# Two transformer blocks, mixture-of-experts then ternary feed-forward, with quantised output

A Trainium2 kernel in raw Bass, and a series of changes to it. Each change is traced through the code, then its result is given.

The kernel runs eight batches through two blocks in a software pipeline: a first pass, a `Fori` loop of `STEADY` = 6 passes, a last and a final pass, with block 1 working one batch behind block 0. Every engine walks the same list of stages from `ORDERS` and does its own part of each. Weights for the q/k projections and the eight experts' gate and up projections arrive in two alternating `raw` buffers and are split by the scalar and vector engines into a high and a low part. Matmul results of the stages in `BANKED` go through `RING` = 3 PSUM banks, and `take` waits for the count that the bank's previous reader raises. Explicit semaphores, with counts computed from the batch index, order all engines and DMAs.

## The inputs

The reference program's inputs, by name, type and shape:

~~~text
L0_attn_qkv: float32 [8, 256, 256]
L0_attn_in_proj: float32 [768, 256]
L0_attn_in_proj_bias: float32 [768]
L0_attn_out_w: float32 [256, 256]
L0_attn_out_b: float32 [256]
L0_attn_alibi_slopes: float32 [16]
L0_ffn_Wg: float32 [8, 256, 256]
L0_ffn_Wu: float32 [8, 256, 256]
L0_ffn_Wd: float32 [8, 256, 256]
L0_ffn_Wr: float32 [256, 8]
L0_ffn_temperature: float32 [1]
L1_attn_Wq: float32 [16, 256, 16]
L1_attn_bq: float32 [16, 16]
L1_attn_Wk: float32 [16, 256, 16]
L1_attn_bk: float32 [16, 16]
L1_attn_Wv: float32 [16, 256, 16]
L1_attn_bv: float32 [16, 16]
L1_attn_Wo: float32 [256, 256]
L1_attn_bo: float32 [256]
L1_ffn_W1: float32 [1024, 256]
L1_ffn_b1: float32 [1024]
L1_ffn_W2: float32 [256, 1024]
L1_ffn_b2: float32 [256]
~~~

## The kernel

This version passes the check below. Parts that the changes do not touch are left out, as marked.

~~~python
from contextlib import ExitStack
import numpy as np
import concourse.bass as bass
from concourse import mybir
F32 = mybir.dt.float32
F16 = mybir.dt.float16
BF16 = mybir.dt.bfloat16
I32 = mybir.dt.int32
ALU = mybir.AluOpType
ACT = mybir.ActivationFunctionType
AX = mybir.AxisListType
R_MAX = bass.bass_isa.ReduceOp.max
R_ADD = bass.bass_isa.ReduceOp.add
P = 128
B, S, D = 8, 256, 256
H, C = 16, 16
NT = S // P
NK = D // P
E, F = 8, 256
NF = F // P
HID = 1024
NH = HID // P
PAD = 32
G4 = P // PAD
SPLITS = 6
KR = SPLITS * C
EPS = 1e-5
CLAMP = 1e-10
MASKED = -1e30
BIG = 3e38
WSCALE = 16.0
GOLD_C = 1.0 / np.e
GOLD_LO = 0.5 - np.log(4.0 / 3.0)
GOLD_HI = 0.5
QMAX = 7.0
ROUND = 1.5 * 2.0 ** 23
BANKED = {"tr0", "q0", "k0", "v0", "gate", "up", "down", "op0",
          "tr1", "w1", "q1", "k1", "v1", "w2", "op1"}
RING = 3
def with_heads(order, last):
    out = []
    for item in order:
        if isinstance(item, int):
            out.append(("score", item, 0))
            first = order[[isinstance(x, int) for x in order].index(True)]
            if item - 1 >= first:
                out.append(("norm", item - 1, 0))
            if item - 2 >= first:
                out.append(("turn", item - 2, 0))
                if (item - 2) % G4 == G4 - 1:
                    out.append(("value", (item - 2) // G4, 0))
        elif item == "flush_a":
            out += [("norm", last, 0), ("turn", last - 1, 0)]
        elif item == "flush_b":
            out += [("turn", last, 0), ("value", last // G4, 0)]
        else:
            out.append(item)
    return out
def front(d):
    return {n: (n, 0, d) for n in ("ln0a", "ln0b", "tr0", "q0", "k0", "r0", "m0", "l0", "xe")} | \
           {"v0a": ("v0", 0, d), "v0b": ("v0", 1, d)}
def main_stage(name, arg=0):
    return (name, arg, 0)
def block1(name, arg=0):
    return (name, arg, -1)
def first_pass():
    f, g = front(0), front(1)
    gate, up, down = ([main_stage(n, e) for e in range(E)] for n in ("gate", "up", "down"))
    sp = [("split", i, 0) for i in range(2 + E)]
    order = [("setup", 0, 0), f["ln0a"], ("setup", 2, 0), sp[0], f["ln0b"], f["tr0"], sp[1], f["q0"], f["k0"], f["xe"], f["r0"], f["v0a"], f["m0"],
             f["v0b"], f["l0"], ("setup", 1, 0), main_stage("rt1"), sp[2], gate[0], up[0], main_stage("rt2"), sp[3], gate[1], up[1],
             16, down[0], 17, sp[4], gate[2], 18, up[2], 19, down[1], 20, sp[5], gate[3], 21, up[3], 22, down[2], 23,
             sp[6], gate[4], 24, up[4], 25, down[3], 26, ("tern", 0, 0), sp[7], gate[5], 27, up[5], 28, down[4], 29,
             sp[8], gate[6], 30, up[6], g["ln0a"], 31, down[5], sp[9], ("tern", 1, 0), gate[7], "flush_a", g["ln0b"], up[7], "flush_b", g["tr0"],
             down[6], g["q0"], g["k0"], g["r0"], g["v0a"], g["m0"], g["v0b"], g["l0"], g["xe"], down[7],
             main_stage("op0")]
    return with_heads(order, 31)
def steady_pass(with_front):
    g = front(1)
    gate, up, down = ([main_stage(n, e) for e in range(E)] for n in ("gate", "up", "down"))
    w1 = [block1("w1", a) for a in range(NH // 2)]
    order = [block1("ln1a"), main_stage("rt1"), 0, gate[0], block1("ln1b"), 1, up[0], main_stage("rt2"), 2, block1("tr1"),
             3, gate[1], block1("q1"), block1("k1"), 4, up[1], block1("r1"), 5, down[0], block1("m1"), block1("v1"),
             6, block1("l1"), 7, *w1, gate[2], up[2], down[1], 8, 9, gate[3], 10, 11, up[3], 12, 13, down[2], 14, 15,
             gate[4], 16, up[4], 17, down[3], block1("w2", 0), 18, block1("w2", 1), 19, gate[5], main_stage("op0"), 20, up[5], 21, down[4],
             g["ln0a"], 22, g["ln0b"], 23, gate[6], g["tr0"], 24, up[6], g["q0"], g["k0"], 25, down[5], g["r0"], g["v0a"], 26,
             g["m0"], g["v0b"], 27, gate[7], g["l0"], 28, up[7], g["xe"], 29, down[6], 30, 31, "flush_a", down[7], "flush_b",
             block1("op1", 0), block1("op1", 1)]
    if not with_front:
# ... lines 90 to 92 left out
def final_pass():
    w1 = [block1("w1", a) for a in range(NH // 2)]
    order = [block1("ln1a"), block1("ln1b"), block1("tr1"), block1("q1"), block1("k1"), block1("r1"), block1("v1"), block1("m1"), block1("l1"),
             *w1, 0, block1("w2", 0), 1, block1("w2", 1), *range(2, 16), "flush_a", "flush_b", block1("op1", 0), block1("op1", 1)]
    return with_heads(order, 15)
def uses(order):
    return sum(s[0] in BANKED for s in order)
ORDERS = {"first": first_pass(), "steady": steady_pass(True), "last": steady_pass(False), "final": final_pass()}
USES_STEADY = uses(ORDERS["steady"])
assert USES_STEADY % RING == 0
ROUNDS = USES_STEADY // RING
STEADY = B - 2
USES_BEFORE = {"first": 0, "steady": uses(ORDERS["first"]), "last": uses(ORDERS["first"]) + USES_STEADY * STEADY}
USES_BEFORE["final"] = USES_BEFORE["last"] + uses(ORDERS["last"])
PASS_OF = {"first": 0, "steady": 1, "last": B - 1, "final": B}
ACC_STEPS = E + 1
class Index:
    def __init__(self, reg, off):
        self.reg, self.off = reg, off
    def plus(self, d):
        return Index(self.reg, self.off + d)
    def at(self, per, extra=0):
        v = self.off * per + extra
        return v if self.reg is None else self.reg * per + v
class Stage:
    def __init__(self, kind, step, it):
        self.name, self.arg, d = step
        self.kind, self.it, self.n = kind, it, it.plus(d)
        self.bank = self.filled = self.before = self.place = None
def stages(kind, it):
    out, users, place = [], [None] * RING, 0
    use = USES_BEFORE[kind]
# ... lines 125 to 136 left out
def head_block(st):
    return {"first": 0, "final": 1}.get(st.kind, st.arg // H)
def group_block(st):
    return {"first": 0, "final": 1}.get(st.kind, st.arg // (H // G4))
def batch_of(st, block):
    return st.it if block == 0 else st.it.plus(-1)
def heads_before(st, extra=0):
    return st.it.at(2 * H, st.arg - H + extra)
def groups_before(st, extra=0):
    return st.it.at(2 * H // G4, st.arg - H // G4 + extra)
def groups_of_block(st, block):
    end = 2 * H // G4 if (block == 1) != (st.kind in ("first", "final")) else H // G4
    return st.it.at(2 * H // G4, end - H // G4)
def wait(eng, sem, value):
    if not (isinstance(value, int) and value <= 0):
        eng.wait_ge(sem, value)
def settle(eng, passed):
    eng.sem_inc(passed, 1)
def run_passes(eng, do, before_block1):
    for st in stages("first", Index(None, 0)):
        do(st)
    before_block1()
    with eng.Fori(0, STEADY) as j:
        for st in stages("steady", Index(j, 1)):
            do(st)
    for st in stages("last", Index(None, B - 1)):
        do(st)
    for st in stages("final", Index(None, B)):
        do(st)
def two_blocks(nc, x, wqk0, bqk0, wv0, vb0, wo0, ob0, slopes, wg, wu, wd, temp,
               wqk1, bqk1, wv1, vb1, wo1, ob1, w1t, b1c, w2t, b2, out):
    with ExitStack() as ctx:
        def sb(name, shape, dt=F32):
            return ctx.enter_context(nc.sbuf_tensor(name, shape, dt))
        def sem(name):
            return ctx.enter_context(nc.semaphore(name))
        score_ps = [ctx.enter_context(nc.psum_tensor(f"score_ps{i}", [P, 512], F32)) for i in range(2)]
        turn_ps = [ctx.enter_context(nc.psum_tensor(f"turn_ps{i}", [P, 512], F32)) for i in range(2)]
        value_ps = ctx.enter_context(nc.psum_tensor("value_ps", [P, 512], F32))
        gen_ps = [ctx.enter_context(nc.psum_tensor(f"gen_ps{i}", [P, 512], F32)) for i in range(RING)]
# ... lines 177 to 256 left out
        scr = [[nc.dram_tensor(f"scr_{n}{l}", (SPLITS, C * H, S), BF16).ap() for n in "qk"] for l in range(2)]
        y_dram = nc.dram_tensor("y_dram", (B * NT, P, D), F32).ap()
        x2_dram = nc.dram_tensor("x2_dram", (B * NT, P, D), F32).ap()
# ... lines 260 to 324 left out
        RT = 25
        TERN = 10
        NC = 11
        POOL_IDENT, POOL_BEFORE, POOL_BIAS1, POOL_REL, POOL_WO, POOL_MH, POOL_PT = 2, 4, 6, 7, 9, 10, 11
        SET_V0, SET_HALF, SET_BQ, SET_REL, SET_BIAS0 = 1, 3, 5, 6, 6 + H
        def read_by(st):
            n, a, l = st.n, st.arg, int(st.name[-1]) if st.name[-1] in "01" else None
            return {
                "tr": lambda: (s_xl[l], n.at(1, 1)),
                "q": lambda: (s_ph[l], n.at(8, 4)),
                "k": lambda: (s_ph[l], n.at(8, 8)),
                "v": lambda: (s_v[l], n.at(NT, a + 1 if l == 0 else NT)),
                "gate": lambda: (s_ga, n.at(E, a + 1)),
                "up": lambda: (s_h0, n.at(E, a + 1)),
                "down": lambda: (s_acc, n.at(NT * ACC_STEPS, NT * st.place + NT)),
                "w1": lambda: (s_h1, n.at(NH, 2 * a + 2)),
                "w2": lambda: (s_y, n.at(NT, a + 1)),
                "op": lambda: (s_x2, n.at(NT, a + 1)) if l else (s_acc, n.at(NT * ACC_STEPS, NT * st.place + NT)),
            }[st.name if st.name in ("w1", "w2") else st.name.rstrip("01")]()
        block = ctx.enter_context(nc.Block())
        @block.sync
        def _(sp):
            def load_x(n):
                wait(sp, s_xl[0], n.at(1))
                if n.reg is not None:
                    settle(sp, s_sp)
                sp.dma_start(x0[:], x_tiles[:, bass.ds(n.at(NT), NT), :]).then_inc(s_x, 16)
            def load_raw(i):
                if i >= 2:
                    wait(sp, s_lo, i - 1)
                dst = raw[i % 2]
                if i in (0, E + 1):
                    sp.dma_start(dst.rearrange("p (k n) -> p k n", k=NK),
                                 (wqk0, wqk1)[i // E].rearrange("(k p) n -> p k n", p=P)).then_inc(s_raw[i % 2], 16)
                else:
                    d = dst.rearrange("p (m k f) -> p m k f", m=2, k=NK)
                    for m, w in enumerate((wg, wu)):
                        sp.dma_start(d[:, m], w[i - 1].rearrange("(k p) f -> p k f", p=P)).then_inc(s_raw[i % 2], 16)
            def store_parts(l, n):
                wait(sp, s_pl[l], n.at(1, 1))
                flat = parts[:].rearrange("p a s m n -> p a s (m n)")
                for a, (lo, hi) in enumerate(((0, 3), (3, 5), (5, 6))):
                    sp.dma_start(scr[l][0][lo:hi].rearrange("s (p m) n -> p s (m n)", p=P),
                                 flat[:, 0, 0:hi - lo]).then_inc(s_scr[l], 16)
                    sp.dma_start(scr[l][1][lo:hi].rearrange("s (p m) n -> p s (m n)", p=P),
                                 flat[:, 1, a:a + 1].broadcast_to([P, hi - lo, 2 * S])).then_inc(s_scr[l], 16)
            def load_stack(l, n, it, u):
                wait(sp, s_scr[l], n.at(96, 96))
                if n.reg is not None:
                    settle(sp, s_sp)
                wait(sp, s_sc, it.at(2 * H, 8 * (u - 1) - H))
                half = slice(8 * (u % 2), 8 * (u % 2) + 8)
                for src, dst in zip(scr[l], (q_stack, k_stack)):
                    sp.dma_start(dst[u % 2][:], src.rearrange("s (c h) n -> (s c) h n", h=H)[:, half, :])\
                      .then_inc(s_stack[u % 2], 16)
# ... lines 380 to 434 left out
        def _(pool):
            pool.memset(ident[:], 0.0).then_inc(s_pool, 1)
            pool.wait_ge(s_pool, 1)
            pool.affine_select(out=ident[:], in_=ident[:], compare_op=ALU.not_equal, fill=1.0, base=0,
                               pattern=[[-1, P]], channel_multiplier=1).then_inc(s_pool, 1)
            pool.memset(before[:], 1.0).then_inc(s_pool, 1)
            pool.wait_ge(s_pool, 3)
            pool.affine_select(out=before[:], in_=before[:], compare_op=ALU.is_gt, fill=0.0, base=0,
                               pattern=[[1, E], [-1, E]], channel_multiplier=0).then_inc(s_pool, 1)
            pool.memset(bias1[:], 0.0).then_inc(s_pool, 1)
            pool.wait_ge(s_pool, 5)
            pool.affine_select(out=bias1[:, P:S], in_=bias1[:, P:S], compare_op=ALU.is_ge, fill=MASKED, base=0,
                               pattern=[[-1, P]], channel_multiplier=1).then_inc(s_pool, 1)
            pool.iota(rel_i, pattern=[[1, S]], base=-P, channel_multiplier=-1).then_inc(s_pool, 1)
            for l in range(2):
                pool.memset(wo_sb[l][:], 0.0).then_inc(s_pool, 1)
            pool.memset(minus_half[:], -0.5).then_inc(s_pool, 1)
            pool.memset(pt[:, :, 0:P], CLAMP).then_inc(s_pool, 1)
            pool.wait_ge(s_pool, POOL_PT)
            for t in range(NF * 2):
                pool.dma_start(wd_sb[:, 2 * t:2 * t + 2], wd[2 * t:2 * t + 2].rearrange("e (k p) d -> p e k d", p=P))\
                    .then_inc(s_wd, 16)
            for l, w in enumerate((wo0, wo1)):
                for j in range(G4):
                    pool.dma_start(wo_sb[l][PAD * j:PAD * j + C, :, :],
                                   w.rearrange("(g j c) d -> j c g d", j=G4, c=C)[j]).then_inc(s_wo, 16)
            pool.dma_start(w1_raw.rearrange("p (k n) -> p k n", k=NK),
                           w1t.rearrange("(k p) n -> p k n", p=P)).then_inc(s_w1, 16)
            pool.dma_start(w2_raw.rearrange("p (a n) -> p a n", a=NH),
                           w2t.rearrange("(a p) n -> p a n", p=P)).then_inc(s_w1, 16)
            def do(st):
                n, name = st.n, st.name
                if name in ("ln0a", "ln1a"):
                    l = int(name[2])
                    src = (x0, acc)[l]
                    wait(pool, s_st[l], n.at(5, 5))
                    pool.tensor_tensor(rstd[l][:], var[l][:], minus_half[:], ALU.pow).then_inc(s_rstd[l], 1)
                    if st.kind == "first":
                        pool.wait_ge(s_c, 16 * NC)
                    if l == 0:
                        wait(pool, s_x, n.at(16, 16))
                        wait(pool, s_acc, n.at(NT * ACC_STEPS, NT - NT * ACC_STEPS))
                    else:
                        wait(pool, s_x2, n.at(NT))
                    for t in range(NT):
                        pool.tensor_tensor(xb[l][:, t], src[:, t], ob[l][:], ALU.add).then_inc(s_xb[l], 1)
                if name == "xe":
                    wait(pool, s_xl[0], n.at(1, 1))
                    wait(pool, s_acc, n.at(NT * ACC_STEPS, -NT))
                    if st.kind == "steady":
                        settle(pool, s_gps)
                    pool.tensor_copy(xe_hi[:].bitcast(I32), xt_hi[0][:].bitcast(I32)).then_inc(s_xe, 1)
                    pool.tensor_copy(xe_lo[:].bitcast(I32), xt_lo[0][:].bitcast(I32)).then_inc(s_xe, 1)
                if name == "tern":
                    i = st.arg
                    pool.wait_ge(s_t, TERN * i + 1)
                    pool.partition_all_reduce(t_amax[:, i:i + 1], t_max[:, i:i + 1], P, R_MAX).then_inc(s_tp, 1)
                    pool.wait_ge(s_t, TERN * i + 7)
                    pool.partition_all_reduce(t_tot[:, i], t_sum[:, i], P, R_ADD).then_inc(s_tp, 1)
                    if i == 1:
                        pool.wait_ge(s_lo, 2 + E)
                        pool.wait_ge(s_hi, 2 + E)
                        pool.memset(v_sb[1][:], 0.0).then_inc(s_v1z, 1)
            run_passes(pool, do, lambda: None)
            pool.wait_ge(s_q, 1)
            pool.partition_all_reduce(yred[:, 1:2], yred[:, 0:1], P, R_MAX).then_inc(s_qp, 1)
        @block.scalar
        def _(act):
# ... lines 503 to 508 left out
            for dst, src in small:
                act.dma_start(dst, src).then_inc(s_c, 16)
            act.wait_ge(s_c, 16 * len(small))
            assert NC == len(small)
            def do(st):
                n, name, b = st.n, st.name, st.bank
                g = gen_ps[b] if b is not None else None
                if name == "split":
                    i = st.arg
                    act.wait_ge(s_raw[i % 2], 16 * sum(1 if a in (0, E + 1) else 2 for a in range(i % 2, i + 1, 2)))
                    hi = qk_hi[i // E][:].rearrange("p k n -> p (k n)") if i in (0, E + 1) else \
                        gu_hi[:, i - 1].rearrange("p m k f -> p (m k f)")
                    act.activation(hi, raw[i % 2], ACT.Copy, scale=WSCALE).then_inc(s_hi, 1)
                if name in ("tr0", "tr1"):
                    l = int(name[2])
                    wait(act, full[b], st.filled)
                    if l == 1:
                        wait(act, s_v[1], n.at(NT))
                    act.activation(xt[l][:].rearrange("p k s -> p (k s)"), g[:, :], ACT.Copy).then_inc(s_xh[l], 1)
                    if l == 0:
                        wait(act, s_xe, n.at(2))
                    act.activation(xt_hi[l][:].rearrange("p k s -> p (k s)"), g[:, :], ACT.Copy).then_inc(s_xh[l], 1)
                if name in ("q0", "k0", "q1", "k1"):
                    l, a = int(name[1]), "qk".index(name[0])
                    if n.reg is None and n.off == 0 and l == 0 and a == 0:
                        act.wait_ge(s_set, SET_BQ)
                    if a == 0:
                        if l == 0:
# ... lines 537 to 553 left out
                if name == "v0":
                    t = st.arg
                    if t == 0 and n.reg is None and n.off == 0:
                        act.wait_ge(s_set, SET_HALF)
                    wait(act, full[b], st.filled)
                    if t == 0:
# ... lines 560 to 565 left out
                if name == "gate":
# ... lines 567 to 569 left out
                    else:
                        wait(act, s_ga, n.at(E, st.arg))
                    act.activation(tanh_sb[:], g[:, :], ACT.Tanh, scale=0.5 / WSCALE).then_inc(s_tg, 1)
                if name == "w1":
                    if st.arg == 0:
# ... lines 575 to 602 left out
            def before_block1():
                act.wait_ge(s_t, 2 * TERN)
                act.wait_ge(s_v1z, 1)
# ... lines 606 to 614 left out
        def _(pe):
            def take(st):
                if st.before is not None:
                    wait(pe, *read_by(st.before))
                elif st.kind != "first":
                    wait(pe, s_acc, st.it.at(NT * ACC_STEPS))
                    wait(pe, s_x2, st.it.at(NT, -NT))
                return gen_ps[st.bank]
            def do(st):
                n, name = st.n, st.name
                first = n.reg is None and n.off == 0
                if name in ("tr0", "tr1"):
                    l = int(name[2])
                    src = (x0, acc)[l]
                    if first and l == 0:
                        pe.wait_ge(s_pool, POOL_IDENT)
                    wait(pe, s_xn[l], n.at(NT, NT))
                    g = take(st)
# ... lines 633 to 636 left out
                if name in ("q0", "k0", "q1", "k1"):
                    l, a = int(name[1]), "qk".index(name[0])
                    if first and l == 0 and a == 0:
                        pe.wait_ge(s_lo, 1)
                    wait(pe, s_xl[l], n.at(1, 1))
                    g = take(st)
# ... lines 643 to 657 left out
                        for k in range(NK):
                            last = pe.matmul(o, xt[l][:, k, P * t:P * t + P], wv_sb[l][:, k, :],
                                             start=(k == 0), stop=(k == NK - 1))
                    last.then_inc(full[st.bank], 1)
                if name in ("gate", "up"):
                    m = ("gate", "up").index(name)
                    if st.arg == 0 and m == 0:
                        wait(pe, s_xe, n.at(2, 2))
                    if first and m == 0:
                        pe.wait_ge(s_lo, 2 + st.arg)
                    g = take(st)
                    for f in range(NF):
                        cols = slice(P * f, P * f + P)
                        terms = [(w, xx, k) for w, xx in ((gu_hi, xe_hi), (gu_hi, xe_lo), (gu_lo, xe_hi)) for k in range(NK)]
                        for i, (w, xx, k) in enumerate(terms):
                            last = pe.matmul(g[:, S * f:S * f + S], w[:, st.arg, m, k, cols], xx[:, k, :],
                                             start=(i == 0), stop=(i == len(terms) - 1))
                    last.then_inc(full[st.bank], 1)
                if name == "down":
                    if first and st.arg == 0:
                        pe.wait_ge(s_wd, 16 * 4)
                    wait(pe, s_h0, n.at(E, st.arg + 1))
# ... lines 680 to 733 left out
                if name == "value":
# ... lines 735 to 737 left out
                    if gg == 0:
                        wait(pe, s_v[l], nb.at(NT, NT))
                        if st.kind == "first":
                            pe.wait_ge(s_pool, POOL_PT)
                    wait(pe, s_ev, st.it.at(2 * H, G4 * (st.arg + 1) - H))
                    wait(pe, s_at, groups_before(st))
# ... lines 744 to 753 left out
            def before_block1():
                pe.wait_ge(s_lo, 2 + E)
                pe.wait_ge(s_t, 2 * TERN)
                pe.wait_ge(s_c, 16 * NC)
            run_passes(pe, do, before_block1)
        @block.vector
        def _(dve):
            def do(st):
                n, name, b = st.n, st.name, st.bank
                g = gen_ps[b] if b is not None else None
                if name == "setup" and st.arg == 0:
                    dve.memset(v_sb[0][:], 0.0).then_inc(s_set, 1)
                if name == "setup" and st.arg == 2:
                    dve.wait_ge(s_c, 16 * NC)
                    dve.reciprocal(half_t[:], half_t[:]).then_inc(s_set, 1)
                    dve.wait_ge(s_set, 2)
                    dve.tensor_scalar(half_t[:], half_t[:], 0.5, None, ALU.mult).then_inc(s_set, 1)
                    dve.tensor_scalar(bqk[0][:, 0:2], bqk[0][:, 0:2], float(C) ** -0.5, None, ALU.mult)\
                       .then_inc(s_set, 1)
                    dve.tensor_scalar(bqk[1][:, 0:2], bqk[1][:, 0:2], float(C) ** -0.5, None, ALU.mult)\
                       .then_inc(s_set, 1)
                if name == "setup" and st.arg == 1:
                    dve.wait_ge(s_pool, POOL_REL)
                    dve.tensor_copy(rel, rel_i).then_inc(s_set, 1)
                    dve.wait_ge(s_set, SET_REL)
                    for h in range(H):
                        dve.scalar_tensor_tensor(bias0[:, h], rel, slope_sb[:, h:h + 1], bias1[:], ALU.mult, ALU.add)\
                           .then_inc(s_set, 1)
                if name == "split":
                    i = st.arg
                    dve.wait_ge(s_hi, i + 1)
                    qk = i in (0, E + 1)
                    hi, lo = (qk_hi[i // E][:], qk_lo[i // E][:]) if qk else (gu_hi[:, i - 1], gu_lo[:, i - 1])
                    flat = "p k n -> p (k n)" if qk else "p m k f -> p (m k f)"
                    dve.scalar_tensor_tensor(lo.rearrange(flat), raw[i % 2], WSCALE, hi.rearrange(flat),
                                             ALU.mult, ALU.subtract)\
                       .then_inc(s_lo, 1)
                if name == "tern":
                    i, t0 = st.arg, TERN * st.arg
                    w = (w1_raw, w2_raw)[i]
                    t = (t1_sb[:].rearrange("p k n -> p (k n)"), t2_sb[:].rearrange("p a d -> p (a d)"))[i]
                    dve.wait_ge(s_w1, 32)
                    dve.tensor_reduce(t_max[:, i:i + 1], w, AX.X, ALU.max, apply_absolute_value=True).then_inc(s_t, 1)
                    dve.wait_ge(s_tp, 2 * i + 1)
                    dve.tensor_scalar(t_delta[:, i, 0:1], t_amax[:, i:i + 1], 0.05, None, ALU.mult).then_inc(s_t, 1)
                    dve.tensor_scalar(t_delta[:, i, 1:2], t_amax[:, i:i + 1], -0.05, None, ALU.mult).then_inc(s_t, 1)
                    dve.wait_ge(s_t, t0 + 3)
                    dve.tensor_scalar(t, w, t_delta[:, i, 1:2], None, ALU.is_lt).then_inc(s_t, 1)
                    dve.wait_ge(s_t, t0 + 4)
                    dve.scalar_tensor_tensor(t, w, t_delta[:, i, 0:1], t, ALU.is_gt, ALU.subtract).then_inc(s_t, 1)
                    dve.wait_ge(s_t, t0 + 5)
                    dve.tensor_tensor_reduce(out=w, in0=w, in1=t, scale=1.0, scalar=0.0, op0=ALU.mult, op1=ALU.add,
# ... lines 806 to 813 left out
                    dve.wait_ge(s_t, t0 + 9)
                    dve.tensor_tensor(alpha[:, i:i + 1], t_tot[:, i, 0:1], t_tot[:, i, 1:2], ALU.mult).then_inc(s_t, 1)
                if name in ("ln0a", "ln1a"):
                    l = int(name[2])
                    if l == 0:
                        wait(dve, s_x, n.at(16, 16))
                    else:
                        wait(dve, s_acc, n.at(NT * ACC_STEPS, NT * ACC_STEPS))
                    src = (x0, acc)[l]
                    for t in range(NT):
                        dve.bn_stats(stats[:, t], src[:, t]).then_inc(s_st[l], 1)
                    wait(dve, s_st[l], n.at(5, 2))
                    if st.kind == "steady":
                        settle(dve, s_dve)
                    for t in range(NT):
                        dve.bn_aggr(mv[l][:, t], stats[:, t]).then_inc(s_st[l], 1)
                    wait(dve, s_st[l], n.at(5, 4))
                    dve.tensor_scalar(var[l][:], mv[l][:, :, 1], EPS, None, ALU.add).then_inc(s_st[l], 1)
                if name in ("ln0b", "ln1b"):
                    l = int(name[2])
                    src = (x0, acc)[l]
                    wait(dve, s_rstd[l], n.at(1, 1))
                    wait(dve, s_xb[l], n.at(NT, NT))
                    for t in range(NT):
                        dve.tensor_scalar(src[:, t], src[:, t], mv[l][:, t, 0:1], rstd[l][:, t:t + 1],
                                          ALU.subtract, ALU.mult).then_inc(s_xn[l], 1)
                if name in ("tr0", "tr1"):
                    l = int(name[2])
                    wait(dve, s_xh[l], n.at(2, 2))
                    if l == 0:
                        wait(dve, s_xe, n.at(2))
                    dve.tensor_tensor(xt_lo[l][:].rearrange("p k s -> p (k s)"), g[:, :],
                                      xt_hi[l][:].rearrange("p k s -> p (k s)"), ALU.subtract).then_inc(s_xl[l], 1)
                if name in ("r0", "r1"):
                    l = int(name[1])
                    wait(dve, s_ph[l], n.at(8, 8))
                    dve.tensor_tensor(rest[:], rest[:], parts[:, :, 0], ALU.subtract).then_inc(s_pr[l], 1)
                if name in ("l0", "l1"):
                    l = int(name[1])
                    wait(dve, s_pm[l], n.at(1, 1))
                    dve.tensor_tensor(parts[:, :, 2], rest[:], parts[:, :, 1], ALU.subtract).then_inc(s_pl[l], 1)
                if name in ("v0", "v1"):
                    l = int(name[1])
                    for t in ([st.arg] if l == 0 else range(NT)):
# ... lines 858 to 867 left out
                        dve.tensor_tensor(v_sb[l][:, t, :, 0:C], o.rearrange("p (h c) -> p h c", c=C),
                                          vb[l][:].rearrange("p (h c) -> p h c", c=C), ALU.add).then_inc(s_v[l], 1)
                if name == "rt1":
                    def zone(ins):
                        ins.then_inc(s_rt, 1)
# ... lines 873 to 881 left out
                if name == "rt2":
                    per_token = [P, NT, E]
                    pairs = [P, NT, E, E]
                    def route(k, ins):
                        ins.then_inc(s_rt, 1)
                    def after(k):
                        wait(dve, s_rt, n.at(RT, 5 + k))
                    if st.kind == "first":
                        dve.wait_ge(s_pool, POOL_BEFORE)
                    wait(dve, s_re, n.at(2, 2))
                    route(1, dve.tensor_tensor(r_gt[:], r_e2[:].unsqueeze(2).broadcast_to(pairs),
# ... lines 893 to 929 left out
                    after(20)
                    dve.tensor_tensor(w8[:], r_w[:], r_s[:, 0].broadcast_to(per_token), ALU.mult).then_inc(s_w8, 1)
                if name == "gate":
                    wait(dve, s_tg, n.at(E, st.arg + 1))
                    dve.scalar_tensor_tensor(gated[:], tanh_sb[:], 1.0, g[:, :], ALU.add, ALU.mult).then_inc(s_ga, 1)
                if name == "up":
                    wait(dve, full[b], st.filled)
                    wait(dve, s_ga, n.at(E, st.arg + 1))
                    dve.scalar_tensor_tensor(hid0[:, st.arg % 2].rearrange("p f s -> p (f s)"), gated[:],
                                             0.5 / (WSCALE * WSCALE), g[:, :], ALU.mult, ALU.mult).then_inc(s_h0, 1)
                if name == "down":
                    e = st.arg
# ... lines 942 to 968 left out
                    if t == 0:
                        wait(dve, s_xb[1], n.at(NT, NT))
                        wait(dve, s_x2w, n.at(16))
                    dve.tensor_tensor(x2_sb[:, t], g[:, 0:D], xb[1][:, t], ALU.add).then_inc(s_x2, 1)
                if name == "score":
                    s, l = st.arg, head_block(st)
                    k, g = s % 4, score_ps[s % 2]
                    wait(dve, s_sc, heads_before(st, 1))
                    wait(dve, s_tn, heads_before(st, -3))
                    if st.kind == "steady":
                        settle(dve, s_dve)
                    if st.kind == "first":
                        dve.wait_ge(s_set, SET_BIAS0)
                    bias = bias0[:, s % H] if l == 0 else bias1[:]
                    for lo, hi, blo, j in ((0, S, 0, 0), (S, S + P, P, 1)):
                        last = dve.tensor_tensor_reduce(out=probs[:, k, lo:hi], in0=g[:, lo:hi], in1=bias[:, blo:S],
                                                        scale=-1.0, scalar=BIG, op0=ALU.add, op1=ALU.min,
                                                        accum_out=nmax[:, k, j:j + 1])
                    last.then_inc(s_mx, 1)
                if name == "norm":
                    s, l = st.arg, head_block(st)
                    k = s % 4
                    wait(dve, s_ex, heads_before(st, 1))
                    dve.reciprocal(rsum[:, k], esum[:, k]).then_inc(s_rz, 1)
                    wait(dve, s_rz, heads_before(st, 1))
                    for lo, hi, j in ((0, S, 0), (S, S + P, 1)):
                        clamp = (CLAMP, ALU.mult, ALU.max) if l == 0 else (None, ALU.mult)
                        last = dve.tensor_scalar(probs[:, k, lo:hi], probs[:, k, lo:hi], rsum[:, k, j:j + 1], *clamp)
                    last.then_inc(s_nm, 1)
            def before_block1():
                dve.wait_ge(s_v1z, 1)
# ... lines 1000 to 1002 left out
            dve.wait_ge(s_qp, 1)
            dve.tensor_scalar(yred[:, 2:3], yred[:, 1:2], 1.0 / QMAX, 1e-8, ALU.mult, ALU.add).then_inc(s_q, 1)
            dve.wait_ge(s_q, 2)
            dve.reciprocal(yred[:, 3:4], yred[:, 2:3]).then_inc(s_q, 1)
            for c in range(B):
# ... lines 1008 to 1011 left out
                dve.wait_ge(s_q, 4 + 2 * c)
                dve.tensor_scalar(y_c, y_c, ROUND, ROUND, ALU.add, ALU.subtract).then_inc(s_q, 1)
                dve.wait_ge(s_q, 5 + 2 * c)
                dve.scalar_tensor_tensor(y_c, y_c, yred[:, 2:3], x_c, ALU.mult, ALU.add).then_inc(s_qo, 1)
def kernel(L0_attn_qkv, L0_attn_in_proj, L0_attn_in_proj_bias, L0_attn_out_w, L0_attn_out_b, L0_attn_alibi_slopes,
           L0_ffn_Wg, L0_ffn_Wu, L0_ffn_Wd, L0_ffn_Wr, L0_ffn_temperature, L1_attn_Wq, L1_attn_bq, L1_attn_Wk,
# ... lines 1018 to 1020 left out
    def by_channel(w):
        w = w.reshape(-1, H, C).transpose(0, 2, 1)
        return w.reshape(-1, P, 2).transpose(0, 2, 1).reshape(-1, H * C)
    def columns(q, k):
        return np.concatenate([by_channel(q.reshape(1, -1)), by_channel(k.reshape(1, -1))], 1).reshape(4, P).T
# ... lines 1026 to 1054 left out
    args = [nc.dram_tensor("in_" + k, v.shape, mybir.dt.from_np(v.dtype), kind="ExternalInput").ap() for k, v in arrays.items()]
    out = nc.dram_tensor("out_dram", (B, S, D), F32, kind="ExternalOutput").ap()
# ... lines 1057 to 1060 left out
~~~

## The check

Each version is built for the chip and then run in the instruction-level simulator with its race detector on. The run must end, and the outputs must be finite and agree with the reference within bounds. A version can fail by a data race (a PSUM bank conflict among them), a semaphore race, a deadlock, NaN or inf, wrong values, a read of memory that it has not written, or a refusal by the build. The simulator fills memory that was never written with NaN and refuses most reads of bytes that still belong to an earlier tile.

## Change 1, to the kernel above

~~~diff
--- before.py
+++ after.py
@@ -515,9 +515,9 @@
                 g = gen_ps[b] if b is not None else None
                 if name == "split":
                     i = st.arg
-                    act.wait_ge(s_raw[i % 2], 16 * sum(1 if a in (0, E + 1) else 2 for a in range(i % 2, i + 1, 2)))
-                    hi = qk_hi[i // E][:].rearrange("p k n -> p (k n)") if i in (0, E + 1) else \
-                        gu_hi[:, i - 1].rearrange("p m k f -> p (m k f)")
+                    act.wait_ge(s_raw[i % 2], 32 * (i // 2 + 1))
+                    hi = qk_hi[i][:].rearrange("p k n -> p (k n)") if i < 2 else \
+                        gu_hi[:, i - 2].rearrange("p m k f -> p (m k f)")
                     act.activation(hi, raw[i % 2], ACT.Copy, scale=WSCALE).then_inc(s_hi, 1)
                 if name in ("tr0", "tr1"):
                     l = int(name[2])
~~~

The scalar engine's split stage now waits for 32 * (i // 2 + 1) on s_raw and treats indices 0 and 1 as the qk weights, the rest as gate/up weights. Two things are to be checked: whether each s_raw count it awaits is reached by the loads that load_raw has issued by then, and whether the tile it writes is the one the vector engine's split reads at that index.

`load_raw(0)` takes the branch `if i in (0, E + 1)` and issues one DMA with an increment of 16, so `s_raw[0]` stands at 16. The scalar engine's split 0 now waits for 32 * (0 // 2 + 1) = 32. The further loads on `s_raw[0]` have even indices from 2 up, and each begins with `wait(sp, s_lo, i - 1)`, which needs `s_lo` at 1 or more. `s_lo` is raised by the vector engine's split, whose index 0 stands behind `dve.wait_ge(s_hi, i + 1)`. That first `s_hi` increment belongs to the activation behind the wait for 32, and the circle is closed. `ln0b` and `tr0` follow `sp[0]` on the vector engine, so the tensor engine keeps waiting for `s_xn[0]` at 2 and the pool engine for `s_xl[0]` at 1.

The tiles hold a second fault. At index 1 `raw[1]` carries `wg[0]` and `wu[0]`; the scalar engine would write `qk_hi[1]`, while the vector engine reads `gu_hi[:, 0]`. Index 0 agrees on both engines and is never passed, so the deadlock is met first.

Verdict: it deadlocks.

Result: the version deadlocked.

~~~text
DeadlockException: Deadlock detected!
simulate(): machine quiescent with 27 timeline(s) still parked — deadlock:
  core 0 I-1443: parked on DeviceAcquire { device: Engine { engine: PE, component: WAIT_STAGE }, role: OTHER, parts: DeviceParts { mask: 65535, mode: 0 } }
  core 0 I-1443: parked on SemWait { wait: SyncWait { sync_type: semaphore, id: 135, ant_name: Some("s_xn0"), wait_mode: sem_ge_imm, wait_value: Some(2), wait_reg: None }, receive_overhead_ns: 29 }
  core 0 I-1444: parked on DeviceAcquire { device: Engine { engine: PE, component: WAIT_STAGE }, role: OTHER, parts: DeviceParts { mask: 65535, mode: 0 } }
  core 0 I-1445: parked on DeviceAcquire { device: Engine { engine: PE, component: WAIT_STAGE }, role: OTHER, parts: DeviceParts { mask: 65535, mode: 0 } }
[cut]
~~~

## Change 2, to the kernel above

~~~diff
--- before.py
+++ after.py
@@ -823,8 +823,6 @@
                     for t in range(NT):
                         dve.bn_stats(stats[:, t], src[:, t]).then_inc(s_st[l], 1)
                     wait(dve, s_st[l], n.at(5, 2))
-                    if st.kind == "steady":
-                        settle(dve, s_dve)
                     for t in range(NT):
                         dve.bn_aggr(mv[l][:, t], stats[:, t]).then_inc(s_st[l], 1)
                     wait(dve, s_st[l], n.at(5, 4))
@@ -975,10 +973,6 @@
                     k, g = s % 4, score_ps[s % 2]
                     wait(dve, s_sc, heads_before(st, 1))
                     wait(dve, s_tn, heads_before(st, -3))
-                    if st.kind == "steady":
-                        settle(dve, s_dve)
-                    if st.kind == "first":
-                        dve.wait_ge(s_set, SET_BIAS0)
                     bias = bias0[:, s % H] if l == 0 else bias1[:]
                     for lo, hi, blo, j in ((0, S, 0, 0), (S, S + P, P, 1)):
                         last = dve.tensor_tensor_reduce(out=probs[:, k, lo:hi], in0=g[:, lo:hi], in1=bias[:, blo:S],
~~~

The vector engine drops its two steady-pass increments of s_dve and, in the first pass, the score stage's wait for SET_BIAS0 on s_set. Two things are to be checked: whether the setup writes of bias0 are complete before the first score stage reads them, and whether the steady-pass waits on s_st, s_sc and s_tn order the instructions behind them without s_dve.

Setup stage 1 raises `s_set` from `SET_REL` = 6 to 22 with sixteen `scalar_tensor_tensor` instructions into `bias0[:, h]`, on the same engine as the score stage that reads it. In `first_pass` the stages `sp[2]`, `gate[0]`, `up[0]`, `sp[3]`, `gate[1]` and `up[1]` stand between them and score 16. `up[1]` executes `wait(dve, s_ga, n.at(E, st.arg + 1))`, a count of 2 that this engine's own `gate[1]` raises, later in its FIFO queue than the bias writes. The Trainium skill's page "VectorE: DVE Perf Modes" states that a semaphore or one intervening instruction removes a stale read on this engine. Both are present, so `bias0` is complete.

`settle` executes `eng.sem_inc(passed, 1)`: it raises a count and holds nothing back, and no printed line waits for `s_dve`. `wait(dve, s_st[l], n.at(5, 2))` still covers the two `bn_stats` before `bn_aggr`. For head 0 of trip 0 `s_sc` is awaited at 32 - 16 + 1 = 17, sixteen first-pass heads plus this one, and `s_tn` at 13, the head that last held `probs` slot 0. These waits remain in the engine's stream ahead of the instructions they guard.

Verdict: it passes the check.

Result: the version passed the check.

## Change 3, to the kernel above

~~~diff
--- before.py
+++ after.py
@@ -147,6 +147,8 @@
 def groups_of_block(st, block):
     end = 2 * H // G4 if (block == 1) != (st.kind in ("first", "final")) else H // G4
     return st.it.at(2 * H // G4, end - H // G4)
+def ahead(n):
+    return n.plus(1)
 def wait(eng, sem, value):
     if not (isinstance(value, int) and value <= 0):
         eng.wait_ge(sem, value)
@@ -333,7 +335,7 @@
                 "tr": lambda: (s_xl[l], n.at(1, 1)),
                 "q": lambda: (s_ph[l], n.at(8, 4)),
                 "k": lambda: (s_ph[l], n.at(8, 8)),
-                "v": lambda: (s_v[l], n.at(NT, a + 1 if l == 0 else NT)),
+                "v": lambda: (s_v[0], n.at(NT, a + 1)) if l == 0 else (s_v[1], ahead(n).at(NT, NT)),
                 "gate": lambda: (s_ga, n.at(E, a + 1)),
                 "up": lambda: (s_h0, n.at(E, a + 1)),
                 "down": lambda: (s_acc, n.at(NT * ACC_STEPS, NT * st.place + NT)),
~~~

The count of s_v[1] that releases a gen_ps bank after a v1 stage is now computed one iteration later, through a new helper ahead; v0 keeps its count. Two things are to be checked: whether that release covers the vector engine's last read of the bank v1 filled, and whether the s_v[1] count awaited in take can be reached before the waiting matmul stage runs.

`block1` shifts the steady index by -1, so `v1` in trip j has n = j. The vector engine's `v1` stage runs `range(NT)` with one increment of `s_v[1]` each, two per trip, and `first_pass` lists no `v1`. After the `v1` of trip j the count is 2j + 2, and the last read of the bank is done. `ahead(n).at(NT, NT)` gives 2(j + 1) + 2 = 2j + 4. A count that high lies beyond the last read, so the bank is covered.

In the steady order `v1` is followed by heads 6 and 7 and `l1`, which take no `gen_ps` bank, and then by four `w1` stages. With a ring of three, `w1` with argument 2 takes the bank that `v1` filled, and `take` waits for `s_v[1]` at 4 in trip 0, where it stands at 2. The missing two increments come from the vector engine's `v1` of trip 1. That stage reads a bank filled by the tensor engine's next `v1`, which stands behind this wait in the tensor engine's own stream. `gate[2]` stands behind it too, so no tanh raises `s_tg`, and the vector engine stops at its `gate[2]` wait. The circle has no exit.

Verdict: it deadlocks.

Result: the version deadlocked.

~~~text
DeadlockException: Deadlock detected!
simulate(): machine quiescent with 27 timeline(s) still parked — deadlock:
  core 0 I-154: parked on SemWait { wait: SyncWait { sync_type: semaphore, id: 164, ant_name: Some("s_sc"), wait_mode: sem_ge_reg, wait_value: None, wait_reg: Some("SP_tmp_151") }, receive_overhead_ns: 0 }
  core 0 I-2211: parked on DeviceAcquire { device: Engine { engine: PE, component: WAIT_STAGE }, role: OTHER, parts: DeviceParts { mask: 65535, mode: 0 } }
  core 0 I-2211: parked on SemWait { wait: SyncWait { sync_type: semaphore, id: 150, ant_name: Some("s_v1"), wait_mode: sem_ge_reg, wait_value: None, wait_reg: Some("PE_tmp_1991") }, receive_overhead_ns: 29 }
  core 0 I-2212: parked on DeviceAcquire { device: Engine { engine: PE, component: WAIT_STAGE }, role: OTHER, parts: DeviceParts { mask: 65535, mode: 0 } }
[cut]
~~~

## Change 4, on top of change 2

~~~diff
--- before.py
+++ after.py
@@ -782,11 +782,10 @@
                 if name == "split":
                     i = st.arg
                     dve.wait_ge(s_hi, i + 1)
-                    qk = i in (0, E + 1)
-                    hi, lo = (qk_hi[i // E][:], qk_lo[i // E][:]) if qk else (gu_hi[:, i - 1], gu_lo[:, i - 1])
-                    flat = "p k n -> p (k n)" if qk else "p m k f -> p (m k f)"
-                    dve.scalar_tensor_tensor(lo.rearrange(flat), raw[i % 2], WSCALE, hi.rearrange(flat),
-                                             ALU.mult, ALU.subtract)\
+                    hi, lo = ((qk_hi[i], qk_lo[i]) if i < 2 else (gu_hi[:, i - 2], gu_lo[:, i - 2]))
+                    flat = "p k n -> p (k n)" if i < 2 else "p m k f -> p (m k f)"
+                    dve.scalar_tensor_tensor((lo[:] if i < 2 else lo).rearrange(flat), raw[i % 2], WSCALE,
+                                             (hi[:] if i < 2 else hi).rearrange(flat), ALU.mult, ALU.subtract)\
                        .then_inc(s_lo, 1)
                 if name == "tern":
                     i, t0 = st.arg, TERN * st.arg
~~~

The vector engine's split stage now takes indices 0 and 1 as qk_hi/qk_lo and index i from 2 up as slot i - 2 of gu_hi/gu_lo. Two things are to be checked: whether the hi tile it reads at index i is the one the scalar engine wrote before s_hi reached i + 1, and whether raw[i % 2] holds the weights that belong to the lo tile it writes.

On the scalar engine index 1 is not in `(0, E + 1)`, so its split writes `gu_hi[:, i - 1]`, slot 0, and raises `s_hi` to 2. The expression `qk_hi[i // E]` yields `qk_hi[0]` at index 0 and `qk_hi[1]` at index 9, since 9 // 8 = 1. The vector engine's split 1 waits for `s_hi` at 2, which is met, and now takes `qk_hi[1]` as `hi`. In `first_pass` `sp[1]` comes right after `f["tr0"]`, while `sp[9]` comes after `down[5]`. The instruction therefore reads `qk_hi[1]` eight splits before its writer runs, and the count that lets it through vouches for another tile.

`load_raw(1)` puts `wg[0]` and `wu[0]` into `raw[1]`, yet the `lo` tile written from it is `qk_lo[1]`. At index 2 `raw[0]` holds expert 1, paired with `gu_hi[:, 0]` from expert 0. This second fault would surface as wrong values in the outputs; the unwritten read in split 1 is met as that instruction executes. A chip would be harmed as well, because these low parts belong to no weight.

Verdict: it reads memory that it has not written, or goes out of bounds.

Result: the version read memory that it had not written, or went out of bounds.

~~~text
RuntimeError: Attempt to read data for sbuf tensor qk_hi1 (id: 10) accessed memory that's uninitialized
~~~

## Change 5, to the kernel above

~~~diff
--- before.py
+++ after.py
@@ -353,13 +353,13 @@
                 if i >= 2:
                     wait(sp, s_lo, i - 1)
                 dst = raw[i % 2]
-                if i in (0, E + 1):
+                if i < 2:
                     sp.dma_start(dst.rearrange("p (k n) -> p k n", k=NK),
-                                 (wqk0, wqk1)[i // E].rearrange("(k p) n -> p k n", p=P)).then_inc(s_raw[i % 2], 16)
+                                 (wqk0, wqk1)[i].rearrange("(k p) n -> p k n", p=P)).then_inc(s_raw[i % 2], 32)
                 else:
                     d = dst.rearrange("p (m k f) -> p m k f", m=2, k=NK)
                     for m, w in enumerate((wg, wu)):
-                        sp.dma_start(d[:, m], w[i - 1].rearrange("(k p) f -> p k f", p=P)).then_inc(s_raw[i % 2], 16)
+                        sp.dma_start(d[:, m], w[i - 2].rearrange("(k p) f -> p k f", p=P)).then_inc(s_raw[i % 2], 16)
             def store_parts(l, n):
                 wait(sp, s_pl[l], n.at(1, 1))
                 flat = parts[:].rearrange("p a s m n -> p a s (m n)")
@@ -515,9 +515,9 @@
                 g = gen_ps[b] if b is not None else None
                 if name == "split":
                     i = st.arg
-                    act.wait_ge(s_raw[i % 2], 16 * sum(1 if a in (0, E + 1) else 2 for a in range(i % 2, i + 1, 2)))
-                    hi = qk_hi[i // E][:].rearrange("p k n -> p (k n)") if i in (0, E + 1) else \
-                        gu_hi[:, i - 1].rearrange("p m k f -> p (m k f)")
+                    act.wait_ge(s_raw[i % 2], 32 * (i // 2 + 1))
+                    hi = qk_hi[i][:].rearrange("p k n -> p (k n)") if i < 2 else \
+                        gu_hi[:, i - 2].rearrange("p m k f -> p (m k f)")
                     act.activation(hi, raw[i % 2], ACT.Copy, scale=WSCALE).then_inc(s_hi, 1)
                 if name in ("tr0", "tr1"):
                     l = int(name[2])
@@ -664,7 +664,7 @@
                     if st.arg == 0 and m == 0:
                         wait(pe, s_xe, n.at(2, 2))
                     if first and m == 0:
-                        pe.wait_ge(s_lo, 2 + st.arg)
+                        pe.wait_ge(s_lo, 3 + st.arg)
                     g = take(st)
                     for f in range(NF):
                         cols = slice(P * f, P * f + P)
@@ -782,11 +782,10 @@
                 if name == "split":
                     i = st.arg
                     dve.wait_ge(s_hi, i + 1)
-                    qk = i in (0, E + 1)
-                    hi, lo = (qk_hi[i // E][:], qk_lo[i // E][:]) if qk else (gu_hi[:, i - 1], gu_lo[:, i - 1])
-                    flat = "p k n -> p (k n)" if qk else "p m k f -> p (m k f)"
-                    dve.scalar_tensor_tensor(lo.rearrange(flat), raw[i % 2], WSCALE, hi.rearrange(flat),
-                                             ALU.mult, ALU.subtract)\
+                    hi, lo = ((qk_hi[i], qk_lo[i]) if i < 2 else (gu_hi[:, i - 2], gu_lo[:, i - 2]))
+                    flat = "p k n -> p (k n)" if i < 2 else "p m k f -> p (m k f)"
+                    dve.scalar_tensor_tensor((lo[:] if i < 2 else lo).rearrange(flat), raw[i % 2], WSCALE,
+                                             (hi[:] if i < 2 else hi).rearrange(flat), ALU.mult, ALU.subtract)\
                        .then_inc(s_lo, 1)
                 if name == "tern":
                     i, t0 = st.arg, TERN * st.arg
~~~

The splits are renumbered so that both qk weights take indices 0 and 1 and the experts follow, in load_raw, both split stages and the gate's s_lo wait; stage order stays. Two things are to be checked: whether loads, s_raw counts and hi/lo tiles agree at every index, and whether s_lo at 3 + st.arg is reachable and covers that expert's gu_hi and gu_lo.

`load_raw` puts `(wqk0, wqk1)[i]` into `raw[i]` for i = 0 and 1 with one DMA of increment 32, and `w[i - 2]` from index 2 up with two DMAs of 16. Each load adds 32 to `s_raw[i % 2]`, and index i is the (i // 2 + 1)-th load of its parity, so `32 * (i // 2 + 1)` is the full sum. The Trainium skill's page "DMA: Bandwidth & Descriptors" allows increments of larger multiples of 16, and the full count means landed data. `wait(sp, s_lo, i - 1)` lets load i start once splits 0 to i - 2 are done, which frees `raw[i % 2]`. Both split stages use `qk_hi[i]` below 2 and slot i - 2 of `gu_hi` above, matching the load at every index.

Expert e is split e + 2, and splits run in order 0 to 9, one `s_lo` increment each. A count of 3 + e means splits 0 to e + 2 have finished; split e + 2 awaited `s_hi` at e + 3 before writing `gu_lo`, so both parts exist. In `first_pass` `sp[2]` precedes `gate[0]`, and so on to `sp[9]` before `gate[7]`, where `s_lo` is 10. The gate's count is reachable.

Verdict: it passes the check.

Result: the version passed the check.
